# A change to a kernel

A Trainium2 kernel in raw Bass. Each change is traced through the code before it is run; then its result is given, and at the end why.

## The inputs

The reference program's inputs, by name, type and shape:

~~~text
x: float32 [128, 32, 512]
cond_128: float32 [128, 128]
fside_S_0: float32 [32]
L0_cond_W0: float32 [128, 128]
L0_cond_b0: float32 [128]
L0_cond_W1: float32 [128, 128]
L0_cond_b1: float32 [128]
L0_cond_W2: float32 [128, 8]
L0_cond_b2: float32 [8]
L0_cond_weight: float32 [8, 32, 32, 1]
L0_cond_bias_k: float32 [8, 32]
L0_attn_Wq: float32 [512, 512]
L0_attn_Wk: float32 [512, 128]
L0_attn_Wv: float32 [512, 128]
L0_attn_Wo: float32 [512, 512]
L0_cond2_weight: float32 [32, 8, 9]
L0_cond2_c_weight: float32 [32, 128]
L0_ffn_base_W: float32 [512, 512]
L0_ffn_base_b: float32 [512]
L0_ffn_router_W: float32 [15, 512]
L0_ffn_router_b: float32 [15]
L0_ffn_A: float32 [8, 16, 512]
L0_ffn_B: float32 [8, 512, 16]
L0_ffn_expert_map: int32 [15]
~~~

## The kernel

This version passes the check below. Parts that the changes do not touch are left out, as marked.

~~~python
from contextlib import ExitStack
import numpy as np
import concourse.bass as bass
from concourse import mybir
F32 = mybir.dt.float32
F32R = mybir.dt.float32r
BF16 = mybir.dt.bfloat16
I32 = mybir.dt.int32
ALU = mybir.AluOpType
ACT = mybir.ActivationFunctionType
AX = mybir.AxisListType
P = 128
B = 128
S = 32
D = 512
NB = P // S
G = B // NB
HD = 16
HALF = HD // 2
NKV = 8
NQ = 4
KC = D // P
PH = 4
TAPS = 9
PAD = 4
SHIFTS = 3
CG = 8
NE = 8
RANK = 16
NR = 2 * NE - 1
NAR = 256
LORA_SCALE = 2.0
NCOND = 8
VW = HD + 1
MASKED = -1e30
C_ID = 0
C_CAUSAL = C_ID + P
C_KV = C_CAUSAL + S
C_SEQ = C_KV + NKV
# ... lines 40 to 59 left out
def live(u):
    return not isinstance(u, int) or 0 <= u < G
def peeled(t, n):
    return isinstance(t, int) and t == n
# ... lines 64 to 66 left out
def build(nc, x, cond, fside, cW0, cb0, cW1, cb1, cW2, cb2, cweight, cbias, Wq, Wk, Wv, Wo,
          convw, convc, baseW, baseb, routerW, routerb, loraA, loraB, emap, const, out):
    with ExitStack() as ctx:
        def sb(name, shape, dt=F32):
            return ctx.enter_context(nc.sbuf_tensor(name, shape, dt))
        def sem(name):
            return ctx.enter_context(nc.semaphore(name))
        cst = sb("cst", [P, C_N])
        ident = cst[:, C_ID:C_ID + P]
        kvmask = cst[:, C_KV:C_KV + NKV]
        seqmask = cst[:, C_SEQ:C_SEQ + NB]
        ident16 = sb("ident16", [P, P], BF16)
        causal16 = sb("causal16", [P, D], BF16)
        wqkv_hi = sb("wqkv_hi", [P, KC, D + 2 * P], F32R)
        wqkv_lo = sb("wqkv_lo", [P, KC, D + 2 * P], F32R)
        wo_hi = sb("wo_hi", [P, NQ, D], F32R)
        wo_lo = sb("wo_lo", [P, NQ, D], F32R)
        base_hi = sb("base_hi", [P, PH, D], F32R)
        base_lo = sb("base_lo", [P, PH, D], F32R)
        ar_hi = sb("ar_hi", [P, PH, NAR], F32R)
        ar_lo = sb("ar_lo", [P, PH, NAR], F32R)
        lora_hi = sb("lora_hi", [P, D], F32R)
        lora_lo = sb("lora_lo", [P, D], F32R)
        mixw = sb("mixw", [P, G, NB, S])
        mixb = sb("mixb", [P, B * S])
        convb = sb("convb", [P, B * S])
        convW = sb("convW", [P, SHIFTS, PH, S])
        basebB = sb("basebB", [P, D])
        routerbB = sb("routerbB", [P, NR])
        emapB = sb("emapB", [P, NR], I32)
# ... lines 97 to 99 left out
        rawq = raw[:, 0:2048].rearrange("p (c n) -> p c n", c=KC)
        rawkv = raw[:, 2048:3072].rearrange("p (c n) -> p c n", c=KC)
        rawA = raw[:, 3072:3584]
        rawB = raw[:, 3584:4096].rearrange("p (j e r) -> p j e r", e=NE, j=PH)
        rawR = raw[:, 4096:4608]
        sx = raw[:, 0:1024]
        pr = raw[:, 1024:2048]
        prT = raw[:, 2048:3072].rearrange("p (k n) -> p k n", k=NKV)
        raw2 = sb("raw2", [P, 4 * D])
        rawo = raw2[:, :].rearrange("p (g n) -> p g n", g=NQ)
        on = raw2[:, 0:D].rearrange("p (b n) -> p b n", b=NB)
        x1 = raw2[:, D:2 * D].rearrange("p (j n) -> p j n", j=PH)
        x1b = raw2[:, 2 * D:3 * D].rearrange("p (j n) -> p j n", j=PH)
        outS = raw2[:, 3 * D:4 * D]
# ... lines 114 to 125 stand in the diff
        cW2S = sb("cW2S", [P, NCOND])
        cb0S = sb("cb0S", [P, 1])
        cb1S = sb("cb1S", [P, 1])
        cb2B = sb("cb2B", [P, NCOND])
# ... lines 130 to 140 stand in the diff
        cvS = sb("cvS", [S, CG * TAPS])
        cvT = sb("cvT", [P, TAPS, S])
        warm = sb("warm", [P, 1])
        xm = sb("xm", [P, D])
        xr = sb("xr", [P, D])
        ys = sb("ys", [P, D])
        y_hi = sb("y_hi", [P, D], F32R)
        y_lo = sb("y_lo", [P, D], F32R)
# ... lines 149 to 158 left out
        x1ph = sb("x1ph", [P, NB, P + 2])
# ... lines 160 to 169 left out
        rest = sb("rest", [P, NR])
        sel = sb("sel", [P, NR])
        selE = sb("selE", [P, NE, NR])
# ... lines 173 to 176 left out
        mixb_dram = nc.dram_tensor("mixb_dram", [B, S], F32, kind="Internal").ap()
        convb_dram = nc.dram_tensor("convb_dram", [B, S], F32, kind="Internal").ap()
# ... lines 179 to 185 stand in the diff
        mixb_in2, wq_lo_pool, pads_sb, q_ps = sem("mixb_in2"), sem("wq_lo_pool"), sem("pads_sb"), sem("q_ps")
        h1_ps, h1_sb, h2_ps, h2_sb = sem("h1_ps"), sem("h1_sb"), sem("h2_ps"), sem("h2_sb")
        lg_ps, aM, aE, aZ, att_sb = sem("lg_ps"), sem("aM"), sem("aE"), sem("aZ"), sem("att_sb")
        attT_ps, attT_sb = sem("attT_ps"), sem("attT_sb")
        ctx_ps, ctx_sb, aggb_ps, aggb_sb = sem("ctx_ps"), sem("ctx_sb"), sem("aggb_ps"), sem("aggb_sb")
# ... lines 191 to 198 stand in the diff
        wqkv_hi_sb, wqkv_lo_sb, wo_hi_sb, wo_lo_sb = sem("wqkv_hi_sb"), sem("wqkv_lo_sb"), sem("wo_hi_sb"), sem("wo_lo_sb")
        emapF_sb, prep_sb = sem("emapF_sb"), sem("prep_sb")
        xm_in, xr_in, out_st = sem("xm_in"), sem("xr_in"), sem("out_st")
        ph_act, ph_dve = sem("ph_act"), sem("ph_dve")
        y_ps, ys_sb, y_hi_sb, y_lo_sb = sem("y_ps"), sem("ys_sb"), sem("y_hi_sb"), sem("y_lo_sb")
        qkv_ps, rope_t, qk_sb, vm_sb = sem("qkv_ps"), sem("rope_t"), sem("qk_sb"), sem("vm_sb")
        qT_ps, qT_sb, kT_sb = sem("qT_ps"), sem("qT_sb"), sem("kT_sb")
        s_ps, mx_sb, sx_sb, p_sb = sem("s_ps"), sem("mx_sb"), sem("sx_sb"), sem("p_sb")
        pT_ps, pT_sb, o_ps, rz_sb, on_sb = sem("pT_ps"), sem("pT_sb"), sem("o_ps"), sem("rz_sb"), sem("on_sb")
# ... lines 208 to 214 left out
        x_g = x.rearrange("(g b) s d -> g (b s) d", b=NB)
        out_g = out.rearrange("(g b) s d -> g (b s) d", b=NB)
        def group(ap, u):
            return ap[bass.ds(u, 1), :, :].rearrange("a p n -> (a p) n")
# ... lines 219 to 225 left out
        def by_phase(copy, phases):
            for j in phases:
                for b in range(NB):
                    last = copy(x1ph[S * j:S * (j + 1), b, 1:P + 1], x1[S * b:S * (b + 1), j, :])
# ... lines 230 to 232 left out
        def _(sp):
            sp.dma_start(condS[:, :], cond).then_inc(ld["cond"], 16)
            sp.dma_start(cst[:, :], const).then_inc(ld["const"], 16)
            sp.dma_start(cW0S[:, :], cW0).then_inc(ld["cW0"], 16)
            sp.dma_start(cb0S[:, :], cb0.rearrange("(p a) -> p a", a=1)).then_inc(ld["cb0"], 16)
            sp.dma_start(cbiasS[:, :], cbias).then_inc(ld["cbias"], 16)
            sp.dma_start(cvS[:, :], convw.rearrange("o i k -> o (i k)")).then_inc(ld["convw"], 16)
            sp.dma_start(ccS[:, :], convc).then_inc(ld["cc"], 16)
# ... lines 241 to 276 stand in the diff
                    wait(sp, x1_sb, t - 1)
                    sp.dma_start(xr[:, :], group(x_g, t - 1)).then_inc(xr_in, 16)
# ... lines 279 to 285 stand in the diff
                steps(t)
            with sp.Fori(3, G - 2) as t:
# ... lines 288 to 292 left out
        def _(pe):
            mm = nc.tensor.matmul
            def product(dst, left, right):
                n = 0
                for c in range(len(left)):
                    (lh, ll), (rh, rl) = left[c], right[c]
                    for a, b in ((lh, rh), (lh, rl), (ll, rh)):
                        last = mm(dst, a, b, start=(n == 0), stop=(n == 3 * len(left) - 1))
                        n += 1
                return last
            pe.wait_ge(ld["const"], 16)
            pe.wait_ge(ld["cond"], 16)
            nc.tensor.transpose(ps[:, 0, 0:P], condS[:, :], ident).then_inc(cT_ps, 1)
            pe.wait_ge(cT_sb, 1)
            pe.wait_ge(ld["cW0"], 16)
            mm(ps[:, 1, 0:P], cW0S[:, :], condT[:, :], start=True, stop=True).then_inc(h1_ps, 1)
# ... lines 309 to 330 stand in the diff
                for k in range(TAPS):
                    last = nc.tensor.transpose(ps[:, 7, (TAPS - 1 - k) * S:(TAPS - k) * S],
                                               cvR[:, k, :, :].rearrange("o c i -> o (c i)"),
                                               cst[0:S, C_ID:C_ID + S])
# ... lines 335 to 354 stand in the diff
                                               rawR[0:NR, :].rearrange("o (p j) -> o j p", j=PH)[:, j, :],
                                               cst[0:NR, C_ID:C_ID + NR])
                    if j % 2:
# ... lines 358 to 366 stand in the diff
                pe.wait_ge(xm_in, 16 * (u + 1))
                wait(pe, out_sb, u - 2)
                for c in range(KC):
                    last = mm(ps[:, 6, c * P:(c + 1) * P], xm[:, c * P:(c + 1) * P],
                              mixw[:, bass.ds(u, 1), :, :].rearrange("p a b o -> p (a b o)"),
                              start=True, stop=True)
                last.then_inc(y_ps, 1)
            def qkv(t):
                pe.wait_ge(y_hi_sb, t + 1)
                pe.wait_ge(y_lo_sb, t + 1)
                wait(pe, sx_sb, 2 * t)
# ... lines 378 to 390 stand in the diff
            def project(u):
                pe.wait_ge(oT_hi_sb, u + 1)
                pe.wait_ge(oT_lo_sb, u + 1)
                o = [tuple(w[:, g, :, :].rearrange("p b q -> p (b q)") for w in (oT_hi, oT_lo)) for g in range(NQ)]
                product(ps[:, 4, :], o, [(wo_hi[:, g, :], wo_lo[:, g, :]) for g in range(NQ)]).then_inc(wo_ps, 1)
            def transpose_qk(t):
                pe.wait_ge(qk_sb, t + 1)
                for g in range(NQ):
# ... lines 399 to 403 left out
            def base(u):
# ... lines 405 to 435 left out
            def transpose_p(t):
                pe.wait_ge(p_sb, 2 * (t + 1))
                for k in range(NKV):
                    last = nc.tensor.transpose(ps[:, 2 + k // 4, (k % 4) * P:(k % 4 + 1) * P], pr[:, k * P:(k + 1) * P], ident)
                    if k % 4 == 3:
                        last.then_inc(pT_ps, 1)
            def values(t):
                wait(pe, zs_sb, t)
                for k in range(NKV):
                    if k % 4 == 0:
                        pe.wait_ge(pT_sb, 2 * t + 1 + k // 4)
                    last = mm(ps[:, 4 + k // 4, (k % 4) * NB * VW:(k % 4 + 1) * NB * VW], prT[:, k, :],
# ... lines 448 to 455 left out
            def transpose_o(t):
                pe.wait_ge(on_sb, t + 1)
                wait(pe, ys_sb, t + 2 if live(t + 1) else 0)
                for b in range(NB):
                    last = nc.tensor.transpose(ps[:, 6, b * P:(b + 1) * P], on[:, b, :], ident)
                last.then_inc(oT_ps, 1)
            def steps(t):
                if live(t):
# ... lines 464 to 470 stand in the diff
                if live(t - 1):
# ... lines 472 to 487 stand in the diff
                    conv(t - 1)
# ... lines 489 to 503 stand in the diff
                    heads(t - 1)
                if live(t):
# ... lines 506 to 508 left out
        def _(act):
            act.dma_start(cW1S[:, :], cW1).then_inc(ld["cW1"], 16)
# ... lines 511 to 516 stand in the diff
            act.wait_ge(warm_sb, 1)
            nc.scalar.activation(warm[:, :], warm[:, :], ACT.Gelu)
            act.wait_ge(h1_ps, 1)
            act.wait_ge(ld["cb0"], 16)
# ... lines 521 to 537 stand in the diff
                    copy(wo_hi[:, g, :].rearrange("p (j n) -> p j n", j=PH),
                         rawo[:, g, :].rearrange("p (n j) -> p j n", j=PH)).then_inc(wo_hi_sb, 1)
# ... lines 540 to 549 stand in the diff
                    act.wait_ge(pads_sb, 1)
                    copy(ar_hi[:, 2 * h:2 * h + 2, 0:P + NR],
                         ps[:, 4 + h, :].rearrange("p (c n) -> p c n", c=2)[:, :, 0:P + NR]).then_inc(ar_hi_sb, 1)
            def steps(t):
                if live(t - 1):
                    act.wait_ge(oT_ps, t)
                    copy(oT_hi[:, :, :, :], ps[:, 6, :].rearrange("p (b g q) -> p g b q", b=NB, g=NQ)).then_inc(oT_hi_sb, 1)
# ... lines 557 to 585 stand in the diff
                        copy(prT[:, 4 * h:4 * h + 4, :].rearrange("p k n -> p (k n)"), ps[:, 2 + h, :]).then_inc(pT_sb, 1)
                if live(t - 1):
                    act.wait_ge(zs_sb, t)
                    copy(z_hi[:, :, :].rearrange("p j n -> p (j n)"), zs).then_inc(z_hi_sb, 1)
# ... lines 590 to 595 stand in the diff
            iterate(act, steps)
        @block.gpsimd
        def _(pool):
# ... lines 599 to 628 stand in the diff
                    nc.gpsimd.tensor_tensor(wo_lo[:, g, :].rearrange("p (j n) -> p j n", j=PH),
                                            rawo[:, g, :].rearrange("p (n j) -> p j n", j=PH),
# ... lines 631 to 648 stand in the diff
                    wait(pool, out_sb, t - 1)
                    nc.gpsimd.tensor_tensor(x1b, x1, basebB[:, :].rearrange("p (n j) -> p j n", j=PH),
                                            ALU.add).then_inc(x1b_sb, 1)
            iterate(pool, steps)
        @block.vector
        def _(dve):
            v = nc.vector
            def minus(dst, value, hi):
                return v.tensor_tensor(dst, value, hi.bitcast(F32), ALU.subtract)
            v.memset(warm[:, :], 0.0).then_inc(warm_sb, 1)
            dve.wait_ge(cT_ps, 1)
            v.tensor_copy(condT[:, :], ps[:, 0, 0:P]).then_inc(cT_sb, 1)
            v.tensor_copy(ident16[:, :], ident)
# ... lines 662 to 667 stand in the diff
            dve.wait_ge(cc_ps, 1)
            v.tensor_copy(ccT[:, :], ps[:, 3, 0:S]).then_inc(cc_sb, 1)
            dve.wait_ge(ctx_ps, 1)
            dve.wait_ge(ld["fside"], 16)
# ... lines 672 to 699 stand in the diff
                                cst[:, C_CONV:C_CONV + S].unsqueeze(1).broadcast_to([P, TAPS, S]), ALU.mult).then_inc(cv_sb, 1)
                dve.wait_ge(cv_sb, 1)
                dve.wait_ge(pads_sb, 1)
                for j in range(PH):
                    for s in range(SHIFTS):
                        at = TAPS - 1 - (PH * (s - 1) + j + PAD)
                        lo, hi = max(0, -at), min(PH, TAPS - at)
                        v.tensor_copy(convW[S * j:S * (j + 1), s, lo:hi, :], cvT[S * j:S * (j + 1), at + lo:at + hi, :])
# ... lines 708 to 714 stand in the diff
                dve.wait_ge(emapF_sb, 1)
                v.tensor_tensor(selE[:, :, :], emapF[:, :].unsqueeze(1).broadcast_to([P, NE, NR]),
                                cst[:, C_E:C_E + NE].unsqueeze(2).broadcast_to([P, NE, NR]), ALU.is_equal).then_inc(emapF_sb, 1)
                dve.wait_ge(emapF_sb, 2)
# ... lines 719 to 725 stand in the diff
                    last = minus(ar_lo[:, 2 * h:2 * h + 2, 0:P + NR],
                                 ps[:, 4 + h, :].rearrange("p (c n) -> p c n", c=2)[:, :, 0:P + NR],
                                 ar_hi[:, 2 * h:2 * h + 2, 0:P + NR])
                last.then_inc(prep_sb, 1)
                dve.wait_ge(ld["routerbB"], 16)
            def route(u):
                dve.wait_ge(ar_sb, u + 1)
                v.tensor_tensor(lg[:, :], arS[:, P:P + NR], routerbB[:, :], ALU.add).then_inc(lg_sb, 1)
# ... lines 734 to 786 left out
            def normalize(t):
                o5 = ps[:, 4:6, 0:4 * NB * VW].rearrange("p a (k b c) -> p a k b c", k=4, b=NB)
                for a in range(2):
# ... lines 790 to 792 left out
                    last = v.tensor_tensor(on.rearrange("p b (k d) -> p k b d", d=HD)[:, 4 * a:4 * a + 4, :, :],
# ... lines 794 to 796 left out
            def steps(t):
                if live(t - 1):
                    dve.wait_ge(oT_ps, t)
                    dve.wait_ge(oT_hi_sb, t)
                    minus(oT_lo[:, :, :, :], ps[:, 6, :].rearrange("p (b g q) -> p g b q", b=NB, g=NQ),
# ... lines 802 to 804 left out
                if live(t):
# ... lines 806 to 814 stand in the diff
                    wait(dve, x1b_sb, t - 1)
                    v.tensor_tensor(x1, ps[:, 4, :].rearrange("p (j n) -> p j n", j=PH),
# ... lines 817 to 825 stand in the diff
                if live(t - 2):
                    dve.wait_ge(hwT_hi_sb, t - 1)
                    minus(hwT_lo[:, :], ps[:, 7, 0:P], hwT_hi[:, :]).then_inc(hwT_lo_sb, 1)
# ... lines 829 to 836 stand in the diff
                    wait(dve, out_st, 16 * (t - 2))
                    v.tensor_tensor(outS.rearrange("p (n j) -> p j n", j=PH),
                                    ps[:, 6, :].rearrange("p (j n) -> p j n", j=PH), x1b, ALU.add).then_inc(out_sb, 1)
                if peeled(t, 1):
                    dve.wait_ge(convb_in, 16)
                if live(t - 1):
                    dve.wait_ge(z_ps, t)
                    v.tensor_tensor(zs.rearrange("p (j n) -> p j n", j=PH), ps[:, 5, :].rearrange("p (j n) -> p j n", j=PH),
# ... lines 845 to 853 stand in the diff
                    v.tensor_tensor(ys[:, :].rearrange("p (c n) -> p c n", c=KC), ps[:, 6, :].rearrange("p (c n) -> p c n", c=KC),
# ... lines 855 to 863 stand in the diff
_INS = ["x", "cond_128", "fside_S_0", "L0_cond_W0", "L0_cond_b0", "L0_cond_W1", "L0_cond_b1", "L0_cond_W2",
# ... lines 865 to 881 left out
~~~

## The check

Each version is built for the chip and then run in the instruction-level simulator with its race detector on. The run must end, and the outputs must be finite and agree with the reference within bounds. A version can fail by a data race, a semaphore race, a deadlock, NaN or inf, wrong values, a read of memory that it has not written, or a refusal by the build. The simulator fills memory that was never written with NaN and refuses most reads of bytes that still belong to an earlier tile.

## Change 1, to the kernel above

~~~diff
--- before.py
+++ after.py
@@ -114,12 +114,19 @@
         raw3 = sb("raw3", [P, 4 * D])
         rawbase = raw3[:, :].rearrange("p (j n) -> p j n", j=PH)
         zs = raw3[:, 0:D]
-        aggS = raw3[:, 0:S * S].rearrange("p (i o) -> p i o", i=S)
-        cwI = raw2[0:NCOND, 0:S * S].rearrange("k (i o) -> k i o", i=S)
+        aggS = convb[:, 0:S * S].rearrange("p (i o) -> p i o", i=S)
+        cwI = convb[0:NCOND, S * S:2 * S * S].rearrange("k (i o) -> k i o", i=S)
+        cwL = convb[:, 2 * S * S:2 * S * S + 2 * S].rearrange("p (h i) -> p h i", h=2)
+        cwB = convb[:, 2 * S * S + 2 * S:2 * S * S + 2 * S + 2 * P].rearrange("p (h b i) -> p h b i", h=2, b=NB)
+        weighed = convb[:, 3 * S * S:3 * S * S + S * NCOND].rearrange("p (k o) -> p k o", k=NCOND)
+        biasR = convb[0:NCOND, 3 * S * S + 512:3 * S * S + 512 + P]
+        ones8 = convb[0:NCOND, 3 * S * S + 768:3 * S * S + 768 + P]
+        mix0 = convb[:, 3 * S * S + 900:3 * S * S + 900 + S]
         network = sb("network", [P, D + P])
         condS, cW0S, cW1S, h1, h2 = (network[:, P * n:P * n + P] for n in range(5))
         t1 = network[:, :]
         t2 = sb("t2", [P, D + P])
+        h2r = t2[:, 0:P]
         condT = sb("condT", [P, P])
         ccS = sb("ccS", [S, P])
         ccT = sb("ccT", [P, S])
@@ -130,11 +137,12 @@
         cbiasS = sb("cbiasS", [NCOND, S])
         cwS = sb("cwS", [NCOND, S, S])
         fsideB = sb("fsideB", [P, S])
-        att = sb("att", [P, NCOND])
-        attE = sb("attE", [P, NCOND])
-        attM = sb("attM", [P, 1])
-        attZ = sb("attZ", [P, 1])
-        attR = sb("attR", [P, 1])
+        att2 = sb("att2", [P, 2, NCOND])
+        attE2 = sb("attE2", [P, 2, NCOND])
+        attM2 = sb("attM2", [P, 2])
+        attZ2 = sb("attZ2", [P, 2])
+        attR2 = sb("attR2", [P, 2])
+        att, attE, attR = att2[:, 1, :], attE2[:, 1, :], attR2[:, 1:2]
         attT = sb("attT", [NCOND, P])
         aggb = sb("aggb", [P, S])
         ctxb = sb("ctxb", [P, S])
@@ -179,7 +187,7 @@
         mixw_dram = nc.dram_tensor("mixw_dram", [B, S, S], F32, kind="Internal").ap()
         bank = [ctx.enter_context(nc.psum_tensor(f"bank{i}", [P, 512], F32)) for i in range(0)]
         ps = ctx.enter_context(nc.psum_tensor("ps", [P, 8, 512], F32))
-        names = ("const cond cc fside cW0 cW1 cW2 cb0 cb1 cb2 cbias cw wq wkv wo base A B R convw basebB "
+        names = ("const cond cc fside cW0 cW1 cW2 cb0 cb1 cb2 cbias cw cwL wq0 wq1 wq2 wq3 wkv wo base A B R convw basebB "
                  "routerbB emap").split()
         ld = {n: sem("ld_" + n) for n in names}
         cT_ps, cT_sb, cc_ps, cc_sb = sem("cT_ps"), sem("cT_sb"), sem("cc_ps"), sem("cc_sb")
@@ -191,8 +199,10 @@
         ctx_dram, aggb_dram, mixb_in, convb_in = sem("ctx_dram"), sem("aggb_dram"), sem("mixb_in"), sem("convb_in")
         cwI_sb, cvR_sb, cv_ps, cv_sb = sem("cwI_sb"), sem("cvR_sb"), sem("cv_ps"), sem("cv_sb")
         warm_sb, aggw_ps, aggw_act, aggw_dve = sem("warm_sb"), sem("aggw_ps"), sem("aggw_act"), sem("aggw_dve")
-        mixw_zero, mixw_out1, mixw_out, mixw_in1 = sem("mixw_zero"), sem("mixw_out1"), sem("mixw_out"), sem("mixw_in1")
+        mixw_zero, mixw_out1, mixw_out, mixw0_sb = sem("mixw_zero"), sem("mixw_out1"), sem("mixw_out"), sem("mixw0_sb")
         mixw_in2, mixw_in = sem("mixw_in2"), sem("mixw_in")
+        cwB_sb, cwR_ps, attE0, weighed_sb, mix0_sb = sem("cwB_sb"), sem("cwR_ps"), sem("attE0"), sem("weighed_sb"), sem("mix0_sb")
+        biasR_sb, ones_sb, mixb0_ps, mixb0_sb = sem("biasR_sb"), sem("ones_sb"), sem("mixb0_ps"), sem("mixb0_sb")
         baseT_ps, arT_ps, loraT_ps = sem("baseT_ps"), sem("arT_ps"), sem("loraT_ps")
         base_hi_sb, base_lo_sb = sem("base_hi_sb"), sem("base_lo_sb")
         ar_hi_sb, ar_lo_sb, lora_hi_sb, lora_lo_sb = sem("ar_hi_sb"), sem("ar_lo_sb"), sem("lora_hi_sb"), sem("lora_lo_sb")
@@ -241,36 +251,45 @@
             sp.dma_start(fsideB[:, :], fside.partition_broadcast(P)).then_inc(ld["fside"], 16)
             sp.wait_ge(ld["cW1"], 16)
             sp.wait_ge(ld["cb1"], 16)
-            sp.dma_start(rawq, Wq.rearrange("(c p) n -> p c n", p=P)).then_inc(ld["wq"], 16)
+            sp.dma_start(xm[:, :], group(x_g, 0)).then_inc(xm_in, 16)
+            for c in range(KC):
+                sp.dma_start(rawq[:, c, :], Wq[c * P:(c + 1) * P, :]).then_inc(ld[f"wq{c}"], 16)
             sp.dma_start(rawkv[:, :, 0:P], Wk.rearrange("(c p) n -> p c n", p=P)).then_inc(ld["wkv"], 16)
             sp.dma_start(rawkv[:, :, P:2 * P], Wv.rearrange("(c p) n -> p c n", p=P)).then_inc(ld["wkv"], 16)
-            sp.dma_start(xm[:, :], group(x_g, 0)).then_inc(xm_in, 16)
+            for j in range(PH):
+                sp.dma_start(rawB[:, j, :, :], loraB.rearrange("e (p j) r -> j p e r", j=PH)[j]).then_inc(ld["B"], 16)
+            sp.dma_start(rawA, loraA.rearrange("e r l -> (e r) l")).then_inc(ld["A"], 16)
+            sp.dma_start(rawR[0:NR, :], routerW).then_inc(ld["R"], 16)
             sp.wait_ge(aggb_sb, 1)
             sp.dma_start(mixb_dram, aggb[:, :]).then_inc(aggb_dram, 16)
-            sp.wait_ge(mixw_zero, 1)
-            sp.wait_ge(aggw_act, 1)
-            sp.wait_ge(aggw_dve, 1)
-            for b in range(NB):
-                sp.dma_start(mixw[S * b:S * (b + 1), 0, b, :], aggS[b:b + 1, :, :]
-                             ).then_inc(mixw_in1, 16)
+            for k in range(NKV):
+                sp.dma_start(rawo[HD * k:HD * (k + 1), :, :],
+                             Wo.rearrange("(k g d) n -> k d g n", k=NKV, g=NQ)[k]).then_inc(ld["wo"], 16)
             def load_mixw(lo, hi, done):
                 for b in range(NB):
                     sp.dma_start(mixw[S * b:S * (b + 1), lo:hi, b, :],
                                  mixw_dram.rearrange("(g b) i o -> b i g o", b=NB)[b, :, lo:hi, :]).then_inc(done, 16)
             mixb_row = mixb_dram.rearrange("b s -> (b s)")
+            sp.wait_ge(y_ps, 1)
+            sp.dma_start(xm[:, :], group(x_g, 1)).then_inc(xm_in, 16)
+            sp.wait_ge(mixw_zero, 1)
+            sp.wait_ge(aggw_act, 1)
+            sp.wait_ge(aggw_dve, 1)
+            sp.dma_start(mixw_dram[NB:4 * NB, :, :], aggS[NB:4 * NB, :, :]).then_inc(mixw_out1, 16)
             sp.wait_ge(aggb_dram, 16)
-            sp.dma_start(mixb[:, 0:P], mixb_row[0:P].partition_broadcast(P)).then_inc(mixb_in, 16)
-            sp.dma_start(mixw_dram[NB:4 * NB, :, :], aggS[NB:4 * NB, :, :]).then_inc(mixw_out1, 16)
-            sp.dma_start(mixw_dram[4 * NB:B, :, :], aggS[4 * NB:B, :, :]).then_inc(mixw_out, 16)
+            sp.dma_start(mixb[:, P:4 * P], mixb_row[P:4 * P].partition_broadcast(P)).then_inc(mixb_in, 16)
             sp.wait_ge(mixw_out1, 16)
             load_mixw(1, 4, mixw_in2)
-            sp.wait_ge(mixw_out, 16)
+            sp.dma_start(rawbase, baseW.rearrange("(p j) l -> p j l", j=PH)).then_inc(ld["base"], 16)
+            sp.dma_start(mixw_dram[4 * NB:B, :, :], aggS[4 * NB:B, :, :]).then_inc(mixw_out, 16)
             sp.wait_ge(ctx_sb, 1)
             sp.dma_start(convb_dram, ctxb[:, :]).then_inc(ctx_dram, 16)
-            sp.dma_start(rawbase, baseW.rearrange("(p j) l -> p j l", j=PH)).then_inc(ld["base"], 16)
+            sp.wait_ge(mixw_out, 16)
             load_mixw(4, G, mixw_in)
-            sp.dma_start(mixb[:, P:], mixb_row[P:].partition_broadcast(P)).then_inc(mixb_in2, 16)
+            sp.dma_start(mixb[:, 4 * P:], mixb_row[4 * P:].partition_broadcast(P)).then_inc(mixb_in2, 16)
             sp.wait_ge(ctx_dram, 16)
+            sp.wait_ge(mixw0_sb, 1)
+            sp.wait_ge(mixb0_ps, 1)
             sp.dma_start(convb[:, :], convb_dram.rearrange("b s -> (b s)").partition_broadcast(P)).then_inc(convb_in, 16)
             def steps(t):
                 if live(t - 1):
@@ -279,7 +298,7 @@
                 if live(t - 2):
                     wait(sp, out_sb, t - 1)
                     sp.dma_start(group(out_g, t - 2), outS).then_inc(out_st, 16)
-                if live(t + 1) and live(t + 2):
+                if live(t + 1) and live(t + 2) and not peeled(t, -1):
                     wait(sp, y_ps, t + 2)
                     sp.dma_start(xm[:, :], group(x_g, t + 2)).then_inc(xm_in, 16)
             for t in range(-1, 3):
@@ -309,22 +328,32 @@
             pe.wait_ge(ld["cW1"], 16)
             pe.wait_ge(h1_sb, 1)
             mm(ps[:, 1, 0:P], cW1S[:, :], h1[:, :], start=True, stop=True).then_inc(h2_ps, 1)
+            pe.wait_ge(cwB_sb, 1)
+            for h in range(2):
+                last = mm(ps[:, 6, h * P:(h + 1) * P], cwB[:, h, :, :].rearrange("p b i -> p (b i)"), ident,
+                          start=True, stop=True)
+            last.then_inc(cwR_ps, 1)
             pe.wait_ge(ld["cW2"], 16)
             pe.wait_ge(h2_sb, 1)
-            mm(ps[:, 1, 0:NCOND], h2[:, :], cW2S[:, :], start=True, stop=True).then_inc(lg_ps, 1)
+            mm(ps[:, 1, 0:NCOND], h2r, cW2S[:, :], start=True, stop=True)
+            mm(ps[:, 1, NCOND:2 * NCOND], h2[:, :], cW2S[:, :], start=True, stop=True).then_inc(lg_ps, 1)
             pe.wait_ge(ld["cc"], 16)
             nc.tensor.transpose(ps[:, 3, 0:S], ccS[:, :], cst[0:S, C_ID:C_ID + S]).then_inc(cc_ps, 1)
             pe.wait_ge(cc_sb, 1)
             mm(ps[:, 7, 0:S], condT[:, :], ccT[:, :], start=True, stop=True).then_inc(ctx_ps, 1)
             pe.wait_ge(att_sb, 1)
-            nc.tensor.transpose(ps[0:NCOND, 0, 0:P], att[:, :], ident).then_inc(attT_ps, 1)
+            nc.tensor.transpose(ps[0:NCOND, 0, 0:P], att, ident).then_inc(attT_ps, 1)
             pe.wait_ge(attT_sb, 1)
             pe.wait_ge(ld["cbias"], 16)
             mm(ps[:, 2, 0:S], attT[:, :], cbiasS[:, :], start=True, stop=True).then_inc(aggb_ps, 1)
-            pe.wait_ge(cwI_sb, 1)
-            for h in range(2):
-                mm(ps[:, 4 + h, :], attT[:, :], cwI[:, S // 2 * h:S // 2 * (h + 1), :].rearrange("k i o -> k (i o)"),
-                   start=True, stop=True).then_inc(aggw_ps, 1)
+            pe.wait_ge(biasR_sb, 1)
+            pe.wait_ge(ones_sb, 1)
+            mm(ps[:, 3, 0:P], ones8, biasR, start=True, stop=True).then_inc(mixb0_ps, 1)
+            def mixing_weights():
+                pe.wait_ge(cwI_sb, 1)
+                for h in range(2):
+                    mm(ps[:, 4 + h, :], attT[:, :], cwI[:, S // 2 * h:S // 2 * (h + 1), :].rearrange("k i o -> k (i o)"),
+                       start=True, stop=True).then_inc(aggw_ps, 1)
             def prepare_conv():
                 pe.wait_ge(cvR_sb, 1)
                 pe.wait_ge(ctx_sb, 1)
@@ -335,20 +364,21 @@
                 last.then_inc(cv_ps, 1)
             def prepare_base(phases):
                 pe.wait_ge(ld["base"], 16)
+                pe.wait_ge(cv_sb, 1)
                 for j in phases:
                     if j >= 2:
                         pe.wait_ge(base_lo_sb, j - 1)
                     for jo in range(PH):
-                        last = nc.tensor.transpose(ps[:, 4 + j % 2, jo * P:(jo + 1) * P],
+                        last = nc.tensor.transpose(ps[:, 6 + j % 2, jo * P:(jo + 1) * P],
                                                    rawbase[:, jo, :].rearrange("o (p j) -> o j p", j=PH)[:, j, :],
                                                    ident)
                     last.then_inc(baseT_ps, 1)
             def prepare_ar():
                 pe.wait_ge(ld["A"], 16)
                 pe.wait_ge(ld["R"], 16)
+                pe.wait_ge(aggw_act, 1)
+                pe.wait_ge(aggw_dve, 1)
                 for j in range(PH):
-                    if j % 2 == 0:
-                        pe.wait_ge(base_lo_sb, 3 + j // 2)
                     at = ps[:, 4 + j // 2, :].rearrange("p (c n) -> p c n", c=2)[:, j % 2, :]
                     nc.tensor.transpose(at[:, 0:P], rawA.rearrange("o (p j) -> o j p", j=PH)[:, j, :], ident)
                     last = nc.tensor.transpose(at[:, P:P + NR],
@@ -358,9 +388,8 @@
                         last.then_inc(arT_ps, 1)
             def prepare_lora():
                 pe.wait_ge(ld["B"], 16 * PH)
-                pe.wait_ge(cv_sb, 1)
                 for j in range(PH):
-                    last = nc.tensor.transpose(ps[:, 7, j * P:(j + 1) * P],
+                    last = nc.tensor.transpose(ps[:, 6, j * P:(j + 1) * P],
                                                rawB[:, j, :, :].rearrange("p e r -> p (e r)"), ident)
                 last.then_inc(loraT_ps, 1)
             def mix(u):
@@ -378,13 +407,13 @@
                 y = [(y_hi[:, c * P:(c + 1) * P], y_lo[:, c * P:(c + 1) * P]) for c in range(KC)]
                 if peeled(t, 0):
                     pe.wait_ge(wqkv_hi_sb, KC)
-                    pe.wait_ge(wqkv_lo_sb, KC // 2)
-                    pe.wait_ge(wq_lo_pool, KC // 2)
+                    pe.wait_ge(wqkv_lo_sb, 2)
+                    pe.wait_ge(wq_lo_pool, 2)
                 product(ps[:, 0, :], y, [(wqkv_hi[:, c, 0:D], wqkv_lo[:, c, 0:D]) for c in range(KC)]
                         ).then_inc(q_ps, 1)
                 if peeled(t, 0):
                     pe.wait_ge(wqkv_hi_sb, KC + 1)
-                    pe.wait_ge(wqkv_lo_sb, KC // 2 + 1)
+                    pe.wait_ge(wq_lo_pool, 3)
                 product(ps[:, 1, 0:2 * P], y,
                         [(wqkv_hi[:, c, D:D + 2 * P], wqkv_lo[:, c, D:D + 2 * P]) for c in range(KC)]
                         ).then_inc(qkv_ps, 1)
@@ -464,7 +493,8 @@
                     qkv(t)
                 if peeled(t, 0):
                     prepare_conv()
-                    prepare_base((0, 1))
+                    prepare_lora()
+                    prepare_ar()
                 if peeled(t, 1):
                     pe.wait_ge(wo_hi_sb, NQ)
                     pe.wait_ge(wo_lo_sb, NQ)
@@ -472,16 +502,16 @@
                     project(t - 1)
                 if live(t):
                     transpose_qk(t)
-                if peeled(t, 0):
-                    prepare_base((2, 3))
-                    prepare_lora()
+                if peeled(t, 1):
+                    pe.wait_ge(prep_sb, 2)
+                    prepare_base((0, 1))
                 if live(t - 2):
                     base(t - 2)
                     transpose_hw(t - 2)
                 if live(t):
                     scores(t)
-                if peeled(t, 0):
-                    prepare_ar()
+                if peeled(t, 1):
+                    prepare_base((2, 3))
                 if live(t - 2):
                     lora(t - 2)
                 if live(t - 1):
@@ -489,15 +519,18 @@
                 if live(t):
                     transpose_p(t)
                 if peeled(t, -1):
-                    pe.wait_ge(mixw_in1, 16 * NB)
+                    pe.wait_ge(mixw0_sb, 1)
                 if peeled(t, 0):
                     pe.wait_ge(mixw_in2, 16 * NB)
+                    pe.wait_ge(prep_sb, 2)
+                if peeled(t, 1):
+                    pe.wait_ge(base_lo_sb, PH)
                 if peeled(t, 2):
                     pe.wait_ge(mixw_in, 16 * NB)
                 if live(t + 1):
                     mix(t + 1)
-                if peeled(t, 0):
-                    pe.wait_ge(prep_sb, 1)
+                if peeled(t, -1):
+                    mixing_weights()
                 if live(t):
                     values(t)
                 if live(t - 1):
@@ -511,6 +544,7 @@
             act.dma_start(cb1S[:, :], cb1.rearrange("(p a) -> p a", a=1)).then_inc(ld["cb1"], 16)
             act.dma_start(cW2S[:, :], cW2).then_inc(ld["cW2"], 16)
             act.dma_start(cb2B[:, :], cb2.partition_broadcast(P)).then_inc(ld["cb2"], 16)
+            act.dma_start(cwL, cweight.rearrange("(h k) o i a -> (k o) h (i a)", h=2)).then_inc(ld["cwL"], 16)
             act.dma_start(cwS[:, :, :], cweight.rearrange("k o i a -> k o (i a)")).then_inc(ld["cw"], 16)
             def copy(dst, src):
                 return nc.scalar.activation(dst, src, ACT.Copy)
@@ -521,17 +555,23 @@
             nc.scalar.activation(h1[:, :], ps[:, 1, 0:P], ACT.Gelu, bias=cb0S[:, :]).then_inc(h1_sb, 1)
             act.wait_ge(h2_ps, 1)
             act.wait_ge(ld["cb1"], 16)
+            nc.scalar.activation(h2r.rearrange("p (b i) -> p b i", b=NB), ps[:, 1, 0:NB].unsqueeze(2).broadcast_to([P, NB, S]),
+                                 ACT.Gelu, bias=cb1S[:, :])
             nc.scalar.activation(h2[:, :], ps[:, 1, 0:P], ACT.Gelu, bias=cb1S[:, :]).then_inc(h2_sb, 1)
             act.wait_ge(aM, 1)
-            nc.scalar.activation(attE[:, :], att[:, :], ACT.Exp, bias=attM[:, :], accum_out=attZ[:, :]).then_inc(aE, 1)
-            act.wait_ge(aggw_ps, 1)
-            copy(aggS[:, 0:S // 2, :].rearrange("p i o -> p (i o)"), ps[:, 4, :]).then_inc(aggw_act, 1)
-            act.wait_ge(ld["wq"], 16)
+            nc.scalar.activation(attE2[:, 0, :], att2[:, 0, :], ACT.Exp, bias=attM2[:, 0:1], accum_out=attZ2[:, 0:1]
+                                 ).then_inc(attE0, 1)
+            nc.scalar.activation(attE, att, ACT.Exp, bias=attM2[:, 1:2], accum_out=attZ2[:, 1:2]).then_inc(aE, 1)
             for c in range(KC):
+                act.wait_ge(ld[f"wq{c}"], 16)
                 copy(wqkv_hi[:, c, 0:D].rearrange("p (g k d) -> p g k d", g=NQ, k=NKV),
                      rawq[:, c, :].rearrange("p (k g d) -> p g k d", k=NKV, g=NQ)).then_inc(wqkv_hi_sb, 1)
-            act.wait_ge(ld["wkv"], 32)
-            copy(wqkv_hi[:, :, D:D + 2 * P], rawkv).then_inc(wqkv_hi_sb, 1)
+            def prepare_kv():
+                act.wait_ge(ld["wkv"], 32)
+                copy(wqkv_hi[:, :, D:D + 2 * P], rawkv).then_inc(wqkv_hi_sb, 1)
+            def keep_mixing_weights():
+                act.wait_ge(aggw_ps, 1)
+                copy(aggS[:, 0:S // 2, :].rearrange("p i o -> p (i o)"), ps[:, 4, :]).then_inc(aggw_act, 1)
             def prepare_wo():
                 act.wait_ge(ld["wo"], 16 * NKV)
                 for g in range(NQ):
@@ -540,10 +580,10 @@
             def prepare_base(phases):
                 for j in phases:
                     act.wait_ge(baseT_ps, j + 1)
-                    copy(base_hi[:, j, :], ps[:, 4 + j % 2, :]).then_inc(base_hi_sb, 1)
+                    copy(base_hi[:, j, :], ps[:, 6 + j % 2, :]).then_inc(base_hi_sb, 1)
             def prepare_lora():
                 act.wait_ge(loraT_ps, 1)
-                copy(lora_hi[:, :], ps[:, 7, :]).then_inc(lora_hi_sb, 1)
+                copy(lora_hi[:, :], ps[:, 6, :]).then_inc(lora_hi_sb, 1)
             def prepare_ar():
                 for h in range(2):
                     act.wait_ge(arT_ps, h + 1)
@@ -557,29 +597,28 @@
                 if live(t - 2):
                     act.wait_ge(lgs_sb, t - 1)
                     nc.scalar.activation(ex[:, :], lgs[:, :], ACT.Exp).then_inc(ex_sb, 1)
-                if peeled(t, 0):
-                    prepare_wo()
-                    prepare_base((0, 1))
                 if live(t):
                     act.wait_ge(qT_ps, t + 1)
                     copy(qT, ps[:, 2, :].rearrange("p (g b q) -> p b g q", g=NQ, b=NB)).then_inc(qT_sb, 1)
+                if peeled(t, 0):
+                    prepare_lora()
+                    prepare_ar()
+                if peeled(t, 1):
+                    prepare_base((0, 1))
                 if live(t - 1):
                     act.wait_ge(x1_sb, t)
                     by_phase(copy, (1, 3)).then_inc(ph_act, 1)
                 if live(t - 2):
                     act.wait_ge(hwT_ps, t - 1)
                     copy(hwT_hi[:, :], ps[:, 7, 0:P]).then_inc(hwT_hi_sb, 1)
-                if peeled(t, 0):
+                if peeled(t, 1):
                     prepare_base((2, 3))
-                    prepare_lora()
                 if live(t):
                     for h in range(2):
                         act.wait_ge(sx_sb, 2 * t + 1 + h)
                         nc.scalar.activation(pr.rearrange("p (k b m) -> p b k m", k=NKV, b=NB)[:, 2 * h:2 * h + 2, :, :],
                                              sx.rearrange("p (b k m) -> p b k m", b=NB, k=NKV)[:, 2 * h:2 * h + 2, :, :],
                                              ACT.Exp, scale=HD ** -0.5).then_inc(p_sb, 1)
-                if peeled(t, 0):
-                    prepare_ar()
                 if live(t):
                     for h in range(2):
                         act.wait_ge(pT_ps, 2 * t + 1 + h)
@@ -590,6 +629,11 @@
                 if live(t + 1):
                     act.wait_ge(ys_sb, t + 2)
                     copy(y_hi[:, :], ys[:, :]).then_inc(y_hi_sb, 1)
+                if peeled(t, -1):
+                    prepare_kv()
+                    keep_mixing_weights()
+                if peeled(t, 0):
+                    prepare_wo()
                 if live(t - 1):
                     act.wait_ge(ar_ps, t)
                     copy(arS[:, :], ps[:, 7, 0:NAR]).then_inc(ar_sb, 1)
@@ -599,30 +643,25 @@
             nc.gpsimd.memset(mixw[:, :, :, :], 0.0).then_inc(mixw_zero, 1)
             pool.wait_ge(ld["cw"], 16)
             nc.gpsimd.tensor_copy(cwI, cwS[:, :, :].rearrange("k o i -> k i o")).then_inc(cwI_sb, 1)
-            nc.gpsimd.memset(x1ph[:, :, :], 0.0)
-            nc.gpsimd.memset(ar_hi[:, :, P + NR:NAR].bitcast(F32), 0.0)
-            nc.gpsimd.memset(ar_lo[:, :, P + NR:NAR].bitcast(F32), 0.0)
-            nc.gpsimd.memset(convW[:, :, :, :], 0.0).then_inc(pads_sb, 1)
-            pool.wait_ge(ld["wq"], 16)
-            pool.wait_ge(ld["wkv"], 32)
-            pool.wait_ge(aggw_ps, 2)
-            for c in range(KC // 2, KC):
+            nc.gpsimd.memset(ones8, 1.0).then_inc(ones_sb, 1)
+            pool.dma_start(emapB[:, :], emap.partition_broadcast(P)).then_inc(ld["emap"], 16)
+            pool.dma_start(routerbB[:, :], routerb.partition_broadcast(P)).then_inc(ld["routerbB"], 16)
+            pool.dma_start(basebB[:, :], baseb.partition_broadcast(P)).then_inc(ld["basebB"], 16)
+            for c in (1, 3):
+                pool.wait_ge(ld[f"wq{c}"], 16)
                 pool.wait_ge(wqkv_hi_sb, c + 1)
                 nc.gpsimd.tensor_tensor(wqkv_lo[:, c, 0:D].rearrange("p (g k d) -> p g k d", g=NQ, k=NKV),
                                         rawq[:, c, :].rearrange("p (k g d) -> p g k d", k=NKV, g=NQ),
                                         wqkv_hi[:, c, 0:D].rearrange("p (g k d) -> p g k d", g=NQ, k=NKV).bitcast(F32),
                                         ALU.subtract).then_inc(wq_lo_pool, 1)
-            pool.wait_ge(mixw_in1, 16 * NB)
-            for k in range(NKV):
-                pool.dma_start(rawo[HD * k:HD * (k + 1), :, :],
-                               Wo.rearrange("(k g d) n -> k d g n", k=NKV, g=NQ)[k]).then_inc(ld["wo"], 16)
-            pool.dma_start(rawA, loraA.rearrange("e r l -> (e r) l")).then_inc(ld["A"], 16)
-            pool.dma_start(rawR[0:NR, :], routerW).then_inc(ld["R"], 16)
-            for j in range(PH):
-                pool.dma_start(rawB[:, j, :, :], loraB.rearrange("e (p j) r -> j p e r", j=PH)[j]).then_inc(ld["B"], 16)
-            pool.dma_start(emapB[:, :], emap.partition_broadcast(P)).then_inc(ld["emap"], 16)
-            pool.dma_start(routerbB[:, :], routerb.partition_broadcast(P)).then_inc(ld["routerbB"], 16)
-            pool.dma_start(basebB[:, :], baseb.partition_broadcast(P)).then_inc(ld["basebB"], 16)
+            pool.wait_ge(ld["wkv"], 32)
+            pool.wait_ge(wqkv_hi_sb, KC + 1)
+            nc.gpsimd.tensor_tensor(wqkv_lo[:, :, D:D + 2 * P], rawkv, wqkv_hi[:, :, D:D + 2 * P].bitcast(F32),
+                                    ALU.subtract).then_inc(wq_lo_pool, 1)
+            nc.gpsimd.memset(x1ph[:, :, :], 0.0)
+            nc.gpsimd.memset(ar_hi[:, :, P + NR:NAR].bitcast(F32), 0.0)
+            nc.gpsimd.memset(ar_lo[:, :, P + NR:NAR].bitcast(F32), 0.0)
+            nc.gpsimd.memset(convW[:, :, :, :], 0.0).then_inc(pads_sb, 1)
             def prepare_wo():
                 for g in range(NQ):
                     pool.wait_ge(wo_hi_sb, g + 1)
@@ -631,18 +670,18 @@
                                             wo_hi[:, g, :].rearrange("p (j n) -> p j n", j=PH).bitcast(F32),
                                             ALU.subtract).then_inc(wo_lo_sb, 1)
             def steps(t):
-                if peeled(t, 0):
-                    prepare_wo()
                 if live(t - 1):
                     pool.wait_ge(zs_sb, t)
                     pool.wait_ge(z_hi_sb, t)
                     nc.gpsimd.tensor_tensor(z_lo[:, :, :].rearrange("p j n -> p (j n)"), zs,
                                             z_hi[:, :, :].rearrange("p j n -> p (j n)").bitcast(F32),
                                             ALU.subtract).then_inc(z_lo_sb, 1)
-                if live(t + 1):
+                if live(t + 1) and not peeled(t, -1):
                     pool.wait_ge(y_hi_sb, t + 2)
                     nc.gpsimd.tensor_tensor(y_lo[:, :], ys[:, :], y_hi[:, :].bitcast(F32),
                                             ALU.subtract).then_inc(y_lo_sb, 1)
+                if peeled(t, 0):
+                    prepare_wo()
                 if live(t - 1):
                     pool.wait_ge(x1_sb, t)
                     pool.wait_ge(ld["basebB"], 16)
@@ -662,6 +701,8 @@
             v.tensor_copy(causal16[:, :].rearrange("p (k m) -> p k m", m=S),
                           cst[:, C_CAUSAL:C_CAUSAL + S].unsqueeze(1).broadcast_to([P, D // S, S]))
             v.tensor_copy(vm[:, :, :, HD], seqmask.unsqueeze(1).broadcast_to([P, NKV, NB]))
+            dve.wait_ge(ld["cwL"], 16)
+            v.tensor_copy(cwB, cwL.unsqueeze(2).broadcast_to([P, 2, NB, S])).then_inc(cwB_sb, 1)
             dve.wait_ge(ld["convw"], 16)
             v.tensor_copy(cvR, cvS[:, :].rearrange("o (i k) -> o k i", i=CG).unsqueeze(2).broadcast_to([S, TAPS, P // CG, CG])
                           ).then_inc(cvR_sb, 1)
@@ -672,28 +713,46 @@
             v.tensor_tensor(ctxb[:, :], ps[:, 7, 0:S], fsideB[:, :], ALU.add).then_inc(ctx_sb, 1)
             dve.wait_ge(lg_ps, 1)
             dve.wait_ge(ld["cb2"], 16)
-            v.tensor_tensor(att[:, :], ps[:, 1, 0:NCOND], cb2B[:, :], ALU.add).then_inc(aZ, 1)
+            v.tensor_tensor(att2[:, :, :], ps[:, 1, 0:2 * NCOND].rearrange("p (a k) -> p a k", a=2),
+                            cb2B[:, :].unsqueeze(1).broadcast_to([P, 2, NCOND]), ALU.add).then_inc(aZ, 1)
             dve.wait_ge(aZ, 1)
-            v.tensor_reduce(attM[:, :], att[:, :], AX.X, ALU.max, negate=True).then_inc(aM, 1)
+            v.tensor_reduce(attM2[:, :], att2[:, :, :], AX.X, ALU.max, negate=True).then_inc(aM, 1)
+            dve.wait_ge(attE0, 1)
+            dve.wait_ge(cwR_ps, 1)
+            v.tensor_tensor(weighed, ps[:, 6, 0:S * NCOND].rearrange("p (k o) -> p k o", k=NCOND),
+                            attE2[:, 0, :].unsqueeze(2).broadcast_to([P, NCOND, S]), ALU.mult).then_inc(weighed_sb, 1)
+            v.reciprocal(attR2[:, 0:1], attZ2[:, 0:1])
             dve.wait_ge(aE, 1)
-            v.reciprocal(attR[:, :], attZ[:, :]).then_inc(aZ, 1)
+            v.reciprocal(attR, attZ2[:, 1:2]).then_inc(aZ, 1)
+            dve.wait_ge(weighed_sb, 1)
+            v.tensor_reduce(mix0, weighed.rearrange("p k o -> p o k"), AX.X, ALU.add).then_inc(mix0_sb, 1)
             dve.wait_ge(aZ, 2)
-            v.tensor_scalar(att[:, :], attE[:, :], attR[:, :], None, ALU.mult).then_inc(att_sb, 1)
+            v.tensor_scalar(att, attE, attR, None, ALU.mult).then_inc(att_sb, 1)
+            dve.wait_ge(mix0_sb, 1)
+            dve.wait_ge(mixw_zero, 1)
+            v.scalar_tensor_tensor(mixw[:, 0, :, :], mix0.unsqueeze(1).broadcast_to([P, NB, S]), attR2[:, 0:1],
+                                   seqmask.unsqueeze(2).broadcast_to([P, NB, S]), ALU.mult, ALU.mult).then_inc(mixw0_sb, 1)
             dve.wait_ge(attT_ps, 1)
             v.tensor_copy(attT[:, :], ps[0:NCOND, 0, 0:P]).then_inc(attT_sb, 1)
+            dve.wait_ge(attT_sb, 1)
+            v.tensor_tensor(biasR.rearrange("k (b o) -> k b o", b=NB), attT[:, 0:NB].unsqueeze(2).broadcast_to([NCOND, NB, S]),
+                            cbiasS[:, :].unsqueeze(1).broadcast_to([NCOND, NB, S]), ALU.mult).then_inc(biasR_sb, 1)
             dve.wait_ge(aggb_ps, 1)
             v.tensor_copy(aggb[:, :], ps[:, 2, 0:S]).then_inc(aggb_sb, 1)
-            dve.wait_ge(aggw_ps, 2)
-            v.tensor_copy(aggS[:, S // 2:S, :].rearrange("p i o -> p (i o)"), ps[:, 5, :]).then_inc(aggw_dve, 1)
-            def prepare_qkv():
-                for c in range(KC // 2):
-                    dve.wait_ge(wqkv_hi_sb, c + 1)
-                    minus(wqkv_lo[:, c, 0:D].rearrange("p (g k d) -> p g k d", g=NQ, k=NKV),
-                          rawq[:, c, :].rearrange("p (k g d) -> p g k d", k=NKV, g=NQ),
-                          wqkv_hi[:, c, 0:D].rearrange("p (g k d) -> p g k d", g=NQ, k=NKV)).then_inc(wqkv_lo_sb, 1)
-            def prepare_kv():
-                dve.wait_ge(wqkv_hi_sb, KC + 1)
-                minus(wqkv_lo[:, :, D:D + 2 * P], rawkv, wqkv_hi[:, :, D:D + 2 * P]).then_inc(wqkv_lo_sb, 1)
+            dve.wait_ge(mixb0_ps, 1)
+            v.tensor_copy(mixb[:, 0:P], ps[:, 3, 0:P]).then_inc(mixb0_sb, 1)
+            def prepare_q(c):
+                dve.wait_ge(ld[f"wq{c}"], 16)
+                dve.wait_ge(wqkv_hi_sb, c + 1)
+                minus(wqkv_lo[:, c, 0:D].rearrange("p (g k d) -> p g k d", g=NQ, k=NKV),
+                      rawq[:, c, :].rearrange("p (k g d) -> p g k d", k=NKV, g=NQ),
+                      wqkv_hi[:, c, 0:D].rearrange("p (g k d) -> p g k d", g=NQ, k=NKV)).then_inc(wqkv_lo_sb, 1)
+            def first_y_lo():
+                dve.wait_ge(y_hi_sb, 1)
+                minus(y_lo[:, :], ys[:, :], y_hi[:, :]).then_inc(y_lo_sb, 1)
+            def keep_mixing_weights():
+                dve.wait_ge(aggw_ps, 2)
+                v.tensor_copy(aggS[:, S // 2:S, :].rearrange("p i o -> p (i o)"), ps[:, 5, :]).then_inc(aggw_dve, 1)
             def prepare_conv():
                 dve.wait_ge(cv_ps, 1)
                 v.tensor_tensor(cvT[:, :, :], ps[:, 7, 0:TAPS * S].rearrange("p (k o) -> p k o", k=TAPS),
@@ -708,7 +767,7 @@
             def prepare_base(phases):
                 for j in phases:
                     dve.wait_ge(base_hi_sb, j + 1)
-                    minus(base_lo[:, j, :], ps[:, 4 + j % 2, :], base_hi[:, j, :]).then_inc(base_lo_sb, 1)
+                    minus(base_lo[:, j, :], ps[:, 6 + j % 2, :], base_hi[:, j, :]).then_inc(base_lo_sb, 1)
             def prepare_experts():
                 dve.wait_ge(ld["emap"], 16)
                 v.tensor_copy(emapF[:, :], emapB[:, :]).then_inc(emapF_sb, 1)
@@ -719,7 +778,7 @@
                 v.tensor_scalar(expert[:, :, :], selE[:, :, :], LORA_SCALE, None, ALU.mult).then_inc(emapF_sb, 1)
             def prepare_lora():
                 dve.wait_ge(lora_hi_sb, 1)
-                minus(lora_lo[:, :], ps[:, 7, :], lora_hi[:, :])
+                minus(lora_lo[:, :], ps[:, 6, :], lora_hi[:, :]).then_inc(prep_sb, 1)
             def prepare_ar():
                 for h in range(2):
                     dve.wait_ge(ar_hi_sb, h + 1)
@@ -806,9 +865,6 @@
                     rope(t)
                 if live(t - 2):
                     route2(t - 2)
-                if peeled(t, 0):
-                    prepare_conv()
-                    prepare_base((0, 1))
                 if live(t - 1):
                     dve.wait_ge(wo_ps, t)
                     dve.wait_ge(xr_in, 16 * t)
@@ -817,9 +873,8 @@
                                     xr[:, :].rearrange("p (n j) -> p j n", j=PH), ALU.add).then_inc(x1_sb, 1)
                 if live(t):
                     keys(t)
-                if peeled(t, 0):
-                    prepare_base((2, 3))
-                    prepare_lora()
+                if peeled(t, 1):
+                    prepare_base((0, 1))
                 if live(t - 1):
                     dve.wait_ge(x1_sb, t)
                     by_phase(v.tensor_copy, (0, 2)).then_inc(ph_dve, 1)
@@ -829,8 +884,12 @@
                 if live(t):
                     softmax(t)
                 if peeled(t, 0):
+                    prepare_lora()
                     prepare_ar()
+                    prepare_conv()
                     prepare_experts()
+                if peeled(t, 1):
+                    prepare_base((2, 3))
                 if live(t - 2):
                     dve.wait_ge(ffn_ps, t - 1)
                     dve.wait_ge(x1b_sb, t - 1)
@@ -845,9 +904,11 @@
                                     convb[:, bass.ds((t - 1) * P, P)].unsqueeze(1).broadcast_to([P, PH, P]),
                                     ALU.add).then_inc(zs_sb, 1)
                 if peeled(t, -1):
-                    prepare_qkv()
+                    prepare_q(0)
+                    dve.wait_ge(mixb0_sb, 1)
+                if peeled(t, 0):
                     dve.wait_ge(mixb_in, 16)
-                if peeled(t, 0):
+                if peeled(t, 2):
                     dve.wait_ge(mixb_in2, 16)
                 if live(t + 1):
                     dve.wait_ge(y_ps, t + 2)
@@ -855,9 +916,11 @@
                                     mixb[:, bass.ds((t + 1) * P, P)].unsqueeze(1).broadcast_to([P, KC, P]),
                                     ALU.add).then_inc(ys_sb, 1)
                 if peeled(t, -1):
-                    prepare_kv()
+                    prepare_q(2)
+                    first_y_lo()
+                    keep_mixing_weights()
                 if peeled(t, 0):
-                    dve.wait_ge(wo_lo_sb, NQ)
+                    dve.wait_ge(wo_lo_sb, 1)
                 if live(t):
                     normalize(t)
             iterate(dve, steps)
~~~

### Trace

1. Hunks in order.
 - Buffers: `aggS`, `cwI`, `cwL`, `cwB`, `weighed`, `biasR`, `ones8` and `mix0` become slices of `convb`; `h2r` is in `t2`; the attention tiles gain a slot, with `att` as slot 1.
 - Semaphores: `ld["wq0..3"]`, `cwL`, `mixw0_sb`, `cwB_sb`, `cwR_ps`, `attE0`, `weighed_sb`, `mix0_sb`, `biasR_sb`, `ones_sb`, `mixb0_ps` and `mixb0_sb` appear.
 - SP: loads are reordered, Wo and the LoRA/router loads arrive, and `xm` group 1 loads in the prologue.
 - PE: `cwR` goes to bank 6, doubled logits to bank 1, `mixb0` to bank 3; the aggregation is deferred to t=-1, lora and ar move earlier within t=0, base moves to t=1 on banks 6/7.
 - ACT: `h2r`, two Exps and per-chunk `wq` waits are added; kv, wo and base preparation move.
 - Pool: chunks 1 and 3 and kv low parts; the first y_lo goes to DVE.
 - DVE: a direct build of `mixw` group 0 and `mixb` group 0, changed preparation order, and `wo_lo_sb` 1 instead of 4.

2. Do the `convb` slices overlap? Columns are aggS 0:1024, cwI 1024:2048, cwL 2048:2112, cwB 2112:2368, weighed 3072:3328, biasR 3584:3712, ones8 3840:3968 and mix0 3972:4004. The tile has 128*32 = 4096 columns. All are disjoint and inside.

3. Can the final `convb` load overwrite a live slice? SP has passed `mixw_out1` and `mixw_out`, so both DMA reads of aggS have landed. `aggw_act` and `aggw_dve` follow the matmuls that read cwI. `mixw0_sb` follows mix0, weighed and, through `cwR_ps`, cwB. `mixb0_ps` covers ones8 and biasR. These waits cover every slice.

4. Is the direct group 0 value right? `cwB` is [(k o), h, b, i]; multiplied with `ident` it gives rows (b i), columns h*128 + k*32 + o, that is W[4h+k, o, i]. `h2r` repeats batch b's column 32 times, so row (b i) of logits slot 0 belongs to batch b. The sum over k times `attR2[:, 0:1]` times `seqmask` gives the block form that the four removed DMAs built. The formula agrees.

5. Same-engine reads after writes on DVE: weighed is guarded by `weighed_sb`, mix0 by `mix0_sb`, and both reciprocals by `dve.wait_ge(aZ, 2)`, since the slot 0 reciprocal precedes the one that increments. attT is guarded by `attT_sb`. The memset of mixw is guarded by `mixw_zero`. `attE2[:, 0]` and `attZ2[:, 0:1]` come under `attE0`.

6. Who writes each input of the new biasR instruction? It reads `attT[:, 0:NB]` and `cbiasS`. The latter is filled by `sp.dma_start(cbiasS[:, :], cbias).then_inc(ld["cbias"], 16)`. DVE's waits directly before it are `attT_ps` 1 and `attT_sb` 1. No DVE line printed waits on `ld["cbias"]`.

7. Could another engine carry the order? The only wait is PE's `pe.wait_ge(ld["cbias"], 16)`. PE issues the transpose with `attT_ps` before it. Its first increment after it is `aggb_ps`, and DVE waits for `aggb_ps` only after the biasR instruction. So PE's wait for `ld["cbias"]` reaches DVE through neither `attT_ps` nor `attT_sb`.

8. Could DVE's earlier waits on later SP loads cover it? `ld["convw"]`, `ld["fside"]` and, through PE, `ld["cc"]` belong to DMAs issued after cbias on the SP queue. The Trainium skill's page "DMA: Bandwidth & Descriptors" says completion is not FIFO per issuing engine: one DMA's full semaphore says nothing about an earlier DMA's other engines. cbiasS has 8 partitions and convw 32, so their engine splits can differ too. The later full counts do not establish an order. The new DVE read of `cbiasS` is unordered with its DMA write.

9. Bank reuse in the prologue: bank 6 (cwR) is read for weighed before `mixw0_sb`, and `mix(0)` waits for that. Bank 3 is read into ccT before `cc_sb`, which PE has passed before `mixb0`. Bank 1 logits follow `h2_sb`, posted by the second of two activations on a FIFO engine.

10. Trip t=-1: pool needs `wqkv_hi_sb` 5 from ACT's `prepare_kv`, which follows y_hi, ys, `y_ps` 1 and `mixw0_sb`. Of pool's work that chain needs only the first memset. No cycle. Low parts: DVE does chunks 0 and 2, pool 1 and 3 and then kv; PE's counts 2, 2 and 3 match.

11. Does the mixed writer of `y_lo_sb` race? DVE gives count 1. Pool's count 2 waits `y_hi_sb` 2, reached through `y_ps` 2, which PE posts after `qkv(0)` has waited for count 1. This is ordered, as is reuse of ys and y_lo.

12. Trip t=0: lora in bank 6 and ar in banks 4/5 are released by `prep_sb` 2 before `mix(1)` and `values(0)`. PE waits both aggw copies before ar. The bank choice of `scores` is in omitted lines. DVE's `wo_lo_sb` 1 is enough for `on`, which covers only rawo g=0; the x1 region is written after `wo_ps`, after PE's full NQ waits.

13. Trip t=1: base phases use banks 6/7; `cv_sb` frees bank 7, and project's oT waits free bank 6. All rawbase transposes precede `conv(0)`, so `zs` cannot overwrite live input. `base_lo_sb` 4 guards bank 6 before `mix(2)`. Middle and last trips use the ordinary path: mixb columns to 4P serve u=1..3, and `mixb_in2` at t=2 precedes u=4. The `xm` loads give one group per `y_ps`, with the t=-1 load moved to the prologue.

14. The visible schedule has no cycle and the values are right if loads land in time. The one fault found is the biasR instruction reading `cbiasS` without its load's semaphore. It is absent of order on every schedule, though data will usually have landed, so the likely report is from the race detector. The remaining doubt is whether the detector credits same-queue DMA order. The forecast is a data race.

Verdict before the run: it fails with a data race (chance of passing: 24 in 100).

### Result

The version passed the check. It also gave the right result on a Trainium2 chip.

## Why change 1 passed

A near version failed with a data race:

~~~text
RaceCondition: Single-core race (core 0)
READ(mixb) without proper synchronization with prior op WRITE(mixb) which is DVE instruction #21, but this READ is only synchronized with DVE instructions through #19.
Prior Instruction I-1315 : DVE TensorCopy wait:S[mixb0_ps]>=1 out=[dt.float32@mixb_set:[[4096, 128], [1, 128]]] in=[dt.float32@ps_set+1536:[[4096, 128], [1, 128]]] 
Current Instruction I-1320 : DVE TensorTensor wait:S[y_ps]>=1 out=[dt.float32@ys_set:[[512, 128], [1, 512]]] in=[dt.float32@ps_set+3072:[[4096, 128], [1, 512]], dt.float32@mixb_set:[[4096, 128], [0, 4], [1, 128]]] op=AluOpType.add  update:S[ys_sb]++1
~~~

From that version to this one:

~~~diff
--- before.py
+++ after.py
@@ -203,5 +203,5 @@
         mixw_in2, mixw_in = sem("mixw_in2"), sem("mixw_in")
         cwB_sb, cwR_ps, attE0, weighed_sb, mix0_sb = sem("cwB_sb"), sem("cwR_ps"), sem("attE0"), sem("weighed_sb"), sem("mix0_sb")
-        biasR_sb, ones_sb, mixb0_ps = sem("biasR_sb"), sem("ones_sb"), sem("mixb0_ps")
+        biasR_sb, ones_sb, mixb0_ps, mixb0_sb = sem("biasR_sb"), sem("ones_sb"), sem("mixb0_ps"), sem("mixb0_sb")
         baseT_ps, arT_ps, loraT_ps = sem("baseT_ps"), sem("arT_ps"), sem("loraT_ps")
         base_hi_sb, base_lo_sb = sem("base_hi_sb"), sem("base_lo_sb")
@@ -741,5 +741,5 @@
             v.tensor_copy(aggb[:, :], ps[:, 2, 0:S]).then_inc(aggb_sb, 1)
             dve.wait_ge(mixb0_ps, 1)
-            v.tensor_copy(mixb[:, 0:P], ps[:, 3, 0:P])
+            v.tensor_copy(mixb[:, 0:P], ps[:, 3, 0:P]).then_inc(mixb0_sb, 1)
             def prepare_q(c):
                 dve.wait_ge(ld[f"wq{c}"], 16)
@@ -906,4 +906,5 @@
                 if peeled(t, -1):
                     prepare_q(0)
+                    dve.wait_ge(mixb0_sb, 1)
                 if peeled(t, 0):
                     dve.wait_ge(mixb_in, 16)
~~~

The tightest new dependency is `mixb` group 0. It used to arrive by DMA under `mixb_in`. Now DVE writes it with `v.tensor_copy(mixb[:, 0:P], ps[:, 3, 0:P])` and reads it again in the add that makes `ys`. The add's other wait, `y_ps` 1, comes after PE's waits for `mixw0_sb` and `biasR_sb`, which DVE posts before that copy, so it cannot cover it. The copy's `.then_inc(mixb0_sb, 1)` and `dve.wait_ge(mixb0_sb, 1)` do.

The near version lacks exactly these. Its message names the copy I-1315 as DVE instruction #21, and the add I-1320 as synchronized only through #19. The deciding rule is in the message, and the vector engine page agrees that program order does not make a same-engine read-after-write safe. That page also measured that one intervening DVE op removes the stale read, and `prepare_q(0)` issues one here, so harm on a chip is not shown (near version on a chip: not run).

The `cbiasS` read has no wait of its own. By the DMA page, an increment lands after every earlier write of its SDMA engine. The `cbiasS` load has 8 partitions, so at most 8 of the lowest engines; the later `convw` load has 32 partitions, so 16. DVE's wait for `ld["convw"]` at 16 therefore covers it. Why the checker accepted the read is not printed; likely it credits queue order.

The trace in hindsight. Step 8 went wrong: "The later full counts do not establish an order." It took the page's warning, a later one-engine DMA after an earlier sixteen-engine one, and applied it to the reverse case without counting engines. `cbiasS` is `[NCOND, S]`, 8 rows; `cvS` is `[S, CG * TAPS]`, 32 rows, issued later on SP. HWDGE takes the lowest-numbered engines, so 16 include the earlier load's, and each increment is strongly ordered. Both shapes and `dve.wait_ge(ld["convw"], 16)` are printed. Step 6 is right that no direct wait carries the order, and step 7 that PE's wait for `ld["cbias"]` comes too late to carry it; step 14's "absent of order on every schedule" falls with step 8.

Step 5 listed the same-engine dependencies on DVE but left out `mixb[:, 0:P]`. No step tied `mixb0_sb` to the first `ys` add, the place the near version failed. Step 10 is wrong that the chain needs "only the first memset" of pool's work: PE waits for `ones_sb` before `mixb0` and so before `mix(0)`, and pool posts it after the `cwI` copy and the memset of `ones8`. Both precede pool's waits on `wqkv_hi_sb`, so its finding of no cycle stands. Step 13 speaks only of the later `mixb` columns.

To carry over. When a load is replaced by a compute write on the engine that reads the result, check that before the read the engine waits, directly or through another engine that has waited for it, on a semaphore of that write or of a later compute instruction of its own, or drains. Before calling an HWDGE load unordered behind a later waited load of the same queue, count the SDMA engines of both: a later full count on 16 engines covers that queue's earlier writes on them.
